# A change to a kernel

A Trainium2 kernel in Tile. Each change is traced through the code before it is run; then its result is given, and at the end why.

## The kernel

This version passes the check below. Parts that the changes do not touch are left out, as marked.

~~~python
from contextlib import ExitStack
import concourse.bass as bass
import concourse.tile as tile
from concourse import mybir
from concourse._compat import with_exitstack
F32 = mybir.dt.float32
BF = mybir.dt.bfloat16
I32 = mybir.dt.int32
AF = mybir.ActivationFunctionType
ALU = mybir.AluOpType
AX = mybir.AxisListType
PSUM = bass.MemoryType.PSUM
DRAM = bass.MemoryType.DRAM
HEADS = 8
DIM = 16
SCALE = 0.25
EPS = 1e-5
SLOPE = 0.1
FAR = 1e30
@with_exitstack
def general_path(ctx: ExitStack, tc: tile.TileContext, x, src, dst, edge_attr,
                              edge_weight, Wq, bq, Wk, bk, Wv, bv, Wo, bo, lam, out):
    nc = tc.nc
    N, F = x.shape
    E = src.shape[0]
    P = 128
    NH = -(-N // P)
    NREST = N - (NH - 1) * P
    NPART, NFIN = 14, 7
    assert F == P and NH % NPART == 0 and NH % NFIN == 0
    J = E // P
    EREST = E - J * P
    B = 4
    assert J % B == 0 and 0 < EREST < P
    C = 16
    SB = P * C
    NS = -(-E // (4 * SB))
    Q = NS * SB
    R = 32
    LOG, ATT, DST = 24, 24, 25
    consts = ctx.enter_context(tc.tile_pool(name="consts", bufs=1))
    dram = ctx.enter_context(tc.tile_pool(name="dram", bufs=1, space=DRAM))
    q_table = dram.tile([NH * P, F], F32, name="q_table")
    ordered = dram.tile([4 * Q, R], F32, name="ordered")
    states = dram.tile([4 * Q, 3 * R], F32, name="states")
    jp = consts.tile([P, P], I32, name="jp")
    nc.gpsimd.iota(jp, pattern=[[1, P]], base=0, channel_multiplier=-1)
    ident = consts.tile([P, P], F32, name="ident")
    nc.vector.tensor_scalar(ident, jp, 0.0, None, op0=ALU.is_equal)
    ident_b = consts.tile([P, P], BF, name="ident_b")
    nc.vector.tensor_copy(ident_b, ident)
    ident_hi = consts.tile([P, P], BF, name="ident_hi")
    nc.vector.tensor_scalar(ident_hi, ident, float(P), None, op0=ALU.mult)
    earlier = consts.tile([P, P], F32, name="earlier")
    nc.vector.tensor_scalar(earlier, jp, 0.0, None, op0=ALU.is_lt)
    later = consts.tile([P, P], F32, name="later")
    nc.vector.tensor_scalar(later, jp, 0.0, None, op0=ALU.is_gt)
    slots = consts.tile([P, P], BF, name="slots")
    nc.gpsimd.iota(slots, pattern=[[1, P]], base=0, channel_multiplier=0,
                   allow_small_or_imprecise_dtypes=True)
    ones = consts.tile([1, P], F32, name="ones")
    nc.vector.memset(ones, 1.0)
    eps = consts.tile([P, 1], F32, name="eps")
    nc.vector.memset(eps, EPS)
    x_sb = consts.tile([P, NH, F], F32, name="x_sb")
    v_sb = consts.tile([P, NH, F], F32, name="v_sb")
    start = consts.tile([P, NH], F32, name="start")
    end = consts.tile([P, NH], F32, name="end")
    degree = consts.tile([P, NH], F32, name="degree")
    def node_rows(t, lo, hi):
        return t[lo * P:hi * P, :].rearrange("(h p) f -> p h f", p=P)
# ... lines 72 to 76 left out
    wqv = consts.tile([P, 2, F], F32, name="wqv")
    wk = consts.tile([P, F], F32, name="wk")
    wo = consts.tile([P, F], F32, name="wo")
    bqv = consts.tile([1, 2, F], F32, name="bqv")
    bk_row = consts.tile([1, B, F], F32, name="bk_row")
    bo_row = consts.tile([1, B, F], F32, name="bo_row")
# ... lines 83 to 87 left out
    with tc.tile_pool(name="wload", bufs=2) as wload, \
            tc.tile_pool(name="wps", bufs=2, space=PSUM) as wps:
        for w, to in ((Wq, wqv[:, 0, :]), (Wv, wqv[:, 1, :]), (Wk, wk), (Wo, wo)):
            w_in = wload.tile([P, F], F32, name="w_in")
            nc.sync.dma_start(w_in, w)
            w_ps = wps.tile([P, F], F32, name="w_ps")
            nc.tensor.transpose(w_ps, w_in, ident)
            nc.scalar.copy(to, w_ps)
    edges = tc.alloc_tile_pool(name="edges", bufs=1)
    def per_edge(t, to):
        nc.sync.dma_start(to[:, :J], t[:J * P].rearrange("(p j) -> p j", p=P))
        nc.sync.dma_start(to[:EREST, J:], t[J * P:].rearrange("(p j) -> p j", j=1))
    src_i = edges.tile([P, J + 1], I32, name="src_i")
    dst_i = edges.tile([P, J + 1], I32, name="dst_i")
    att = edges.tile([P, J + 1], F32, name="att")
    dst_f = edges.tile([P, J + 1], F32, name="dst_f")
    lo_b = edges.tile([P, J + 1], BF, name="lo_b")
    hi_b = edges.tile([P, J + 1], BF, name="hi_b")
    with tc.tile_pool(name="prep", bufs=1) as prep:
        nc.vector.memset(dst_i[:, J:], 0)
        per_edge(dst, dst_i)
        part = prep.tile([P, J + 1], I32, name="part")
# ... lines 110 to 112 left out
        part = prep.tile([P, J + 1], I32, name="part2")
        nc.vector.tensor_single_scalar(part, dst_i, 7, op=ALU.logical_shift_right)
        nc.vector.tensor_copy(hi_b, part)
        per_edge(src, src_i)
        weight = prep.tile([P, J + 1], F32, name="weight")
        nc.vector.memset(weight[:, J:], 1.0)
        per_edge(edge_weight.rearrange("e o -> (e o)"), weight)
        lam_sb = prep.tile([P, 1], F32, name="lam_sb")
        nc.sync.dma_start(lam_sb, lam[None, :].to_broadcast([P, 1]))
        nc.gpsimd.tensor_tensor(att, weight, lam_sb.to_broadcast([P, J + 1]), op=ALU.pow)
        blank = prep.tile([P, C * R], F32, name="blank")
# ... lines 124 to 126 left out
    def one_hots(pool, j, nb, p):
        oh_lo = pool.tile([P, B, P], BF, name="oh_lo")
        oh_hi = pool.tile([P, B, NH], BF, name="oh_hi")
        for b in range(nb):
            nc.vector.tensor_scalar(oh_lo[:p, b, :], slots[:p, :], lo_b[:p, j + b:j + b + 1], None,
                                    op0=ALU.is_equal)
            nc.vector.tensor_scalar(oh_hi[:p, b, :], slots[:p, :NH], hi_b[:p, j + b:j + b + 1], None,
                                    op0=ALU.is_equal)
        return oh_lo, oh_hi
    with tc.tile_pool(name="node", bufs=2) as node, \
            tc.tile_pool(name="node_ps", bufs=2, space=PSUM) as node_ps, \
            tc.tile_pool(name="hist", bufs=4) as hist, \
            tc.tile_pool(name="hist_ps", bufs=1, space=PSUM) as hist_ps:
        for lo in range(0, NH, NPART):
            mean = node.tile([P, NPART, 2], F32, name="mean")
            inv = node.tile([P, NPART, 1], F32, name="inv")
            for i in range(NPART):
                stats = node.tile([P, 6], F32, name="stats", bufs=4)
# ... lines 145 to 148 left out
            q_sb = node.tile([P, NPART, F], F32, name="q_sb")
            for i in range(NPART):
                h = node.tile([P, F], F32, name="h", bufs=3)
                nc.vector.tensor_scalar(h, x_sb[:, lo + i, :], mean[:, i, 0:1], inv[:, i, :],
                                        op0=ALU.subtract, op1=ALU.mult)
                h_ps = node_ps.tile([P, P], F32, name="h_ps")
                nc.tensor.transpose(h_ps, h, ident)
                hT = node.tile([P, P], F32, name="hT", bufs=3)
                nc.scalar.activation(hT, h_ps, AF.Relu)
                qv_ps = node_ps.tile([P, 2, F], F32, name="qv_ps")
                nc.tensor.matmul(qv_ps, ones, bqv, start=True, stop=False)
                nc.tensor.matmul(qv_ps, hT, wqv, start=False, stop=True)
                nc.scalar.copy(q_sb[:, i, :], qv_ps[:, 0, :])
                nc.scalar.copy(v_sb[:, lo + i, :], qv_ps[:, 1, :])
            nc.sync.dma_start(node_rows(q_table, lo, lo + NPART), q_sb)
        counts = hist_ps.tile([P, NH], F32, name="counts")
        for j, nb, p in groups:
# ... lines 166 to 170 left out
        zeros = hist.tile([P, NH], F32, name="zeros", bufs=1)
        nc.vector.memset(zeros, 0.0)
        upto = hist.tile([P, NH], F32, name="upto", bufs=1)
        nc.vector.tensor_tensor_scan(upto, degree, zeros, 0.0, op0=ALU.add, op1=ALU.add)
        before_ps = hist_ps.tile([P, 1], F32, name="before_ps")
        nc.tensor.matmul(before_ps, later, upto[:, NH - 1:NH], start=True, stop=True)
        before = hist.tile([P, 1], F32, name="before", bufs=1)
        nc.vector.tensor_copy(before, before_ps)
        nc.vector.tensor_scalar(end, upto, before, None, op0=ALU.add)
        nc.vector.tensor_sub(start, end, degree)
    def to_rows(pool, at, shape, name):
        p = shape[0]
        a = pool.tile([P] + shape[1:], I32, name=name + "_a")
        b = pool.tile([P] + shape[1:], I32, name=name + "_b")
        c = pool.tile([P] + shape[1:], I32, name=name + "_c")
        nc.vector.tensor_scalar(a[:p], at, P - 1, 4, op0=ALU.bitwise_and, op1=ALU.logical_shift_left)
        nc.vector.tensor_scalar(b[:p], at, 7, C - 1, op0=ALU.logical_shift_right, op1=ALU.bitwise_and)
        nc.vector.tensor_scalar(c[:p], at, 11, 11, op0=ALU.logical_shift_right,
                                op1=ALU.logical_shift_left)
        nc.vector.tensor_tensor(a[:p], a[:p], b[:p], op=ALU.bitwise_or)
        nc.vector.tensor_tensor(a[:p], a[:p], c[:p], op=ALU.bitwise_or)
        return a
    with tc.tile_pool(name="work", bufs=3) as work, \
            tc.tile_pool(name="tables", bufs=3) as tables, \
            tc.tile_pool(name="edge_ps", bufs=1, space=PSUM) as edge_ps:
        whole = edge_attr[:J * P, :].rearrange("(p j) f -> p j f", p=P)
        table = start
        for j, nb, p in groups:
            ea = work.tile([P, B, F], F32, name="ea", bufs=4)
            if j < J:
                nc.sync.dma_start(ea, whole[:, j:j + nb, :])
            else:
                nc.sync.dma_start(ea[:p, 0, :], edge_attr[J * P:, :])
            qq = work.tile([P, B, 2, F], F32, name="qq", bufs=4)
            for b in range(nb):
                for i, idx in ((0, src_i), (1, dst_i)):
                    nc.gpsimd.indirect_dma_start(
                        out=qq[:p, b, i, :], out_offset=None, in_=q_table,
                        in_offset=bass.IndirectOffsetOnAxis(ap=idx[:p, j + b:j + b + 1], axis=0))
            oh_lo, oh_hi = one_hots(work, j, nb, p)
            loT_ps = edge_ps.tile([P, B, P], BF, name="loT_ps")
            added_ps = edge_ps.tile([P, B, NH], F32, name="added_ps")
            same_ps = edge_ps.tile([P, B, P], F32, name="same_ps")
            for b in range(nb):
# ... lines 215 to 217 left out
                nc.tensor.matmul(same_ps[:p, b, :p], lo_b[:p, j + b:j + b + 1].to_broadcast([p, p]),
                                 ident_b[:p, :p], start=True, stop=False)
                nc.tensor.matmul(same_ps[:p, b, :p], hi_b[:p, j + b:j + b + 1].to_broadcast([p, p]),
                                 ident_hi[:p, :p], start=False, stop=True)
            loT = work.tile([P, B, P], F32, name="loT", bufs=2)
            nc.scalar.copy(loT[:, :nb, :p], loT_ps[:, :nb, :p])
            first_ps = edge_ps.tile([P, B, NH], F32, name="first_ps")
            nexts = tables.tile([P, B, NH], F32, name="nexts")
            at = work.tile([P, 2, B], F32, name="at")
            for b in range(nb):
# ... lines 228 to 230 left out
                same = work.tile([P, P], F32, name="same", bufs=2)
# ... lines 232 to 235 left out
            for b in range(nb):
                own = work.tile([P, NH], F32, name="own", bufs=2)
# ... lines 238 to 240 left out
            place = work.tile([P, B], I32, name="place")
            nc.vector.tensor_add(place[:p, :nb], at[:p, 0, :nb], at[:p, 1, :nb])
            row = to_rows(work, place[:p, :nb], [p, nb], "row")
            eT_ps = edge_ps.tile([P, B, P], F32, name="eT_ps", bufs=2)
            for b in range(nb):
                nc.tensor.transpose(eT_ps[:, b, :p], ea[:p, b, :], ident[:p, :p])
            eT = work.tile([P, B, P], F32, name="eT", bufs=2)
            nc.scalar.copy(eT[:, :nb, :p], eT_ps[:, :nb, :p])
            k_ps = edge_ps.tile([P, B, F], F32, name="k_ps", bufs=2)
            nc.tensor.matmul(k_ps[:p, :nb, :], ones[:, :p], bk_row[:, :nb, :], start=True, stop=False)
            for b in range(nb):
                nc.tensor.matmul(k_ps[:p, b, :], eT[:, b, :p], wk, start=False, stop=(b == nb - 1))
            prod = work.tile([P, B, 3, F], F32, name="prod", bufs=2)
            nc.vector.tensor_mul(prod[:p, :nb, 0:2, :], qq[:p, :nb, :, :],
                                 k_ps[:p, :nb, None, :].to_broadcast([p, nb, 2, F]))
            nc.vector.tensor_mul(prod[:p, :nb, 2, :], qq[:p, :nb, 0, :], qq[:p, :nb, 1, :])
            line = work.tile([P, B, R], F32, name="line")
            nc.vector.tensor_reduce(line[:p, :nb, :LOG],
# ... lines 259 to 263 left out
            for b in range(nb):
                put = nc.gpsimd.indirect_dma_start(
                    out=ordered, out_offset=bass.IndirectOffsetOnAxis(ap=row[:p, b:b + 1], axis=0),
                    in_=line[:p, b, :], in_offset=None)
                tc.declare_no_dep(put.ins, group="puts", reason="each edge has a row of its own")
                tc.add_to_no_dep_group("puts", put.ins)
    edges.release()
    W = 512
    NB = W // P
    lists = ordered.rearrange("(g s e c) r -> s e g (c r)", g=4, s=NS, e=P)
    kept = states.rearrange("(g s e c) r -> s e g c r", g=4, s=NS, e=P)
    with tc.tile_pool(name="scan", bufs=2) as scan, \
            tc.tile_pool(name="scan_ps", bufs=2, space=PSUM) as scan_ps, \
            tc.tile_pool(name="back_ps", bufs=2, space=PSUM) as back_ps:
        last_d, last_m, last_den, last_num = None, None, None, None
        for s in range(NS):
            ls = scan.tile([P, 4, C, R], F32, name="ls", bufs=3)
            nc.sync.dma_start(ls.rearrange("p g c r -> p g (c r)"), lists[s])
            for c0 in range(0, C, NB):
                logit = scan.tile([P, NB, 4 * R], F32, name="logit")
                weight = scan.tile([P, NB, 4 * R], F32, name="weight")
                node_id = scan.tile([P, NB, 4 * R], F32, name="node_id")
# ... lines 286 to 289 left out
                l_ps = scan_ps.tile([P, W], F32, name="l_ps")
                a_ps = scan_ps.tile([P, W], F32, name="a_ps")
                d_ps = scan_ps.tile([P, W], F32, name="d_ps")
# ... lines 293 to 297 left out
                d = scan.tile([P, W + 1], F32, name="d")
                m = scan.tile([P, W + 1], F32, name="m")
                if last_d is None:
                    nc.vector.memset(d[:, 0:1], -1.0)
                    nc.vector.memset(m[:, 0:1], 0.0)
                else:
                    nc.scalar.copy(d[:, 0:1], last_d)
                    nc.scalar.copy(m[:, 0:1], last_m)
                nc.scalar.copy(d[:, 1:], d_ps)
                cut = scan.tile([P, W], F32, name="cut")
                nc.vector.tensor_tensor(cut, d[:, 1:], d[:, :W], op=ALU.not_equal)
                far = scan.tile([P, W], F32, name="far")
                nc.scalar.mul(far, cut, -FAR)
                nc.vector.tensor_tensor_scan(m[:, 1:], far, l_ps, m[:, 0:1], op0=ALU.add, op1=ALU.max)
                fall = scan.tile([P, W], F32, name="fall")
                nc.gpsimd.tensor_tensor(fall, m[:, :W], far, op=ALU.add)
                nc.gpsimd.tensor_tensor(fall, fall, m[:, 1:], op=ALU.subtract)
                keep = scan.tile([P, W], F32, name="keep")
                nc.scalar.activation(keep, fall, AF.Exp, scale=SCALE)
                e = scan.tile([P, W], F32, name="e")
                nc.vector.tensor_sub(e, l_ps, m[:, 1:])
                nc.scalar.activation(e, e, AF.Exp, scale=SCALE)
                ew = scan.tile([P, W], F32, name="ew")
                nc.vector.tensor_mul(ew, e, a_ps)
                den = scan.tile([P, W], F32, name="den")
                num = scan.tile([P, W], F32, name="num")
                nc.vector.tensor_tensor_scan(den, keep, e, 0.0 if last_den is None else last_den,
                                             op0=ALU.mult, op1=ALU.add)
                nc.vector.tensor_tensor_scan(num, keep, ew, 0.0 if last_num is None else last_num,
                                             op0=ALU.mult, op1=ALU.add)
                last_d, last_m = d[:, W:], m[:, W:]
                last_den, last_num = den[:, W - 1:], num[:, W - 1:]
                ts = scan.tile([P, 4, NB, 3, R], F32, name="ts", bufs=3)
                for i, t in enumerate((m[:, 1:], den, num)):
                    t_ps = back_ps.tile([P, NB, 4, R], F32, name="t_ps")
# ... lines 333 to 338 left out
    with tc.tile_pool(name="ends", bufs=1) as ends, \
            tc.tile_pool(name="fin", bufs=2) as fin, \
            tc.tile_pool(name="fin_ps", bufs=2, space=PSUM) as fin_ps:
        valid = ends.tile([P, 4, NH], F32, name="valid")
        pen = ends.tile([P, 4, NH], F32, name="pen")
        spot = ends.tile([P, 4, NH], I32, name="spot")
        some = ends.tile([P, NH], F32, name="some")
        nc.vector.tensor_scalar(some, degree, 0.0, None, op0=ALU.is_gt)
        for g in range(4):
            s_g = fin.tile([P, NH], F32, name="s_g")
            e_g = fin.tile([P, NH], F32, name="e_g")
# ... lines 350 to 356 left out
        for lo in range(0, NH, NFIN):
            st = fin.tile([P, NFIN, 4, 3 * R], F32, name="st", bufs=3)
            for i in range(NFIN):
                for g in range(4):
                    nc.gpsimd.indirect_dma_start(
                        out=st[:, i, g, :], out_offset=None, in_=states,
                        in_offset=bass.IndirectOffsetOnAxis(ap=rows[:, g, lo + i:lo + i + 1], axis=0))
            part = slice(lo, lo + NFIN)
            top = fin.tile([P, NFIN, LOG], F32, name="top")
            for g in range(4):
# ... lines 367 to 369 left out
                if g == 0:
                    nc.vector.tensor_copy(top, m_g)
                else:
                    nc.vector.tensor_max(top, top, m_g)
            sums = fin.tile([P, 2, NFIN, LOG], F32, name="sums")
            for g in range(4):
                w_g = fin.tile([P, NFIN, LOG], F32, name="w_g")
                nc.vector.tensor_sub(w_g, st[:, :, g, 0:LOG], top)
                nc.scalar.activation(w_g, w_g, AF.Exp, scale=SCALE)
                for i in range(2):
# ... lines 380 to 382 left out
                    else:
                        t_g = fin.tile([P, NFIN, LOG], F32, name="t_g")
# ... lines 385 to 388 left out
            score = fin.tile([P, NFIN, HEADS], F32, name="score")
# ... lines 390 to 393 left out
            h = fin.tile([P, NFIN, F], F32, name="h")
# ... lines 395 to 398 left out
            y = fin.tile([P, NFIN, F], F32, name="y")
            for i in range(0, NFIN, B):
                nb = min(B, NFIN - i)
                h_ps = fin_ps.tile([P, B, P], F32, name="h_ps")
                for b in range(nb):
                    nc.tensor.transpose(h_ps[:, b, :], h[:, i + b, :], ident)
                hT = fin.tile([P, B, P], F32, name="hT")
                nc.scalar.copy(hT[:, :nb], h_ps[:, :nb])
                o_ps = fin_ps.tile([P, B, F], F32, name="o_ps")
                nc.tensor.matmul(o_ps[:, :nb, :], ones, bo_row[:, :nb, :], start=True, stop=False)
                for b in range(nb):
                    nc.tensor.matmul(o_ps[:, b, :], hT[:, b, :], wo, start=False, stop=(b == nb - 1))
                o = fin.tile([P, B, F], F32, name="o")
                nc.scalar.copy(o[:, :nb], o_ps[:, :nb])
# ... lines 413 to 420 left out
def ordered_path(ctx: ExitStack, tc: tile.TileContext, flag, x, src, dst, edge_attr, edge_weight,
                 Wq, bq, Wk, bk, Wv, bv, Wo, bo, lam, out):
    nc = tc.nc
    N, F = x.shape
    E = src.shape[0]
    P = 128
    NI = -(-N // P)
    NP = P * NI
    BE, JN = 512, 4
    NB = -(-E // BE)
    S = 5
    T = (NB + S - 1) // S
    G = T - 1
    RB = 4
    RW = NB // RB
    RC = RB * BE
    EL = E - (NB - 1) * BE
    assert S * G + 1 == NB and NB % RB == 0 and EL % JN == 0
    W = 42
    K3 = 3 * W
    H3 = 3 * HEADS
    R = S * H3
    NU, CU = NI // 2, 7
    CH = 2 * CU
    UN = 2 * P
    LAST = N // 2 - (NU - 1) * P
    assert NI % 2 == 0 and NU % CU == 0 and N % 2 == 0 and 96 <= LAST < P
    START, RATE, NEAR = round(G * BE * N / E), BE * N // E, 90
    def parts_of(u):
        return [s for s in range(S)
                if (s == 0 or START * s + RATE - NEAR < UN * (u + 1))
                and (s == S - 1 or UN * u < START * (s + 1) + RATE + NEAR)]
    def stored_at(u):
        of = parts_of(u)
        t = -(-(UN * (u + 1) + NEAR - START * of[0]) // RATE)
        return t + 2 if len(of) == 1 and t < T else None
    dram = ctx.enter_context(tc.tile_pool(name="dram", bufs=1, space=DRAM))
    q_table = dram.tile([NP, F], F32, name="q_table")
    q3_table = dram.tile([3 * NP, F], BF, name="q3_table")
    rel_d = dram.tile([NB, BE], BF, name="rel_d")
    ends_d = dram.tile([NB, JN, P], BF, name="ends_d")
    fa_d = dram.tile([NB, 4, BE], BF, name="fa_d")
    sums = [dram.tile([NP, 2 * H3], F32, name=f"sums{i}") for i in range(S)]
    consts = ctx.enter_context(tc.tile_pool(name="consts", bufs=1))
    jp = consts.tile([P, P], I32, name="jp")
    nc.gpsimd.iota(jp, pattern=[[1, P]], base=0, channel_multiplier=-1)
    ident = consts.tile([P, P], F32, name="ident")
    nc.vector.tensor_scalar(ident, jp, 0.0, None, op0=ALU.is_equal)
    third = consts.tile([P, 1], F32, name="third")
    threes = consts.tile([P, W], F32, name="threes")
# ... lines 471 to 474 left out
    before = consts.tile([P, 1], F32, name="before")
    nc.vector.tensor_scalar(before, third, -1.0, None, op0=ALU.mult)
    ones3 = consts.tile([3, P], BF, name="ones3")
    nc.vector.memset(ones3, 1.0)
    spread = consts.tile([4 * S, 2, R], BF, name="spread")
    mine = consts.tile([4 * S, S, H3], F32, name="mine")
# ... lines 481 to 487 left out
    eps = consts.tile([P, 1], F32, name="eps")
    nc.vector.memset(eps, EPS)
    wq, wv, wk, wo = [consts.tile([P, F], F32, name=n) for n in ("wq", "wv", "wk", "wo")]
    b3 = consts.tile([3, 3, F], BF, name="b3")
    bv3, bk3, bo3 = [b3[:, i, None, :].to_broadcast([3, JN, F]) for i in range(3)]
    bq_all = consts.tile([P, F], F32, name="bq_all")
    inv = consts.tile([P, NI], F32, name="inv")
    shift = consts.tile([P, NI], F32, name="shift")
    blank = consts.tile([P, 2 * 2 * H3], F32, name="blank")
    nc.vector.memset(blank, 0.0)
    src_i = consts.tile([P, NB, JN], I32, name="src_i")
    K4 = 1 + S * JN
    shows = consts.tile([K4, JN, S, W], BF, name="shows")
    ends_t = [consts.tile([K4, P], BF, name=f"ends_t{i}") for i in range(2)]
    for to in ends_t:
        nc.vector.memset(to[0:1, :], 1.0)
    bases = consts.tile([1, T, S], I32, name="bases")
    tops = consts.tile([1, T, S], I32, name="tops")
    LOOK, QQ, AHEAD, EA = 9, 11, 6, 7
    edges = ctx.enter_context(ExitStack())
    gath = edges.enter_context(tc.tile_pool(name="gath", bufs=QQ))
    load = edges.enter_context(tc.tile_pool(name="load", bufs=2))
    pinned = {}
    def pin(inst):
        engine = str(inst.ins.engine)
        if engine in pinned:
            tc.add_manual_dep(inst.ins, pinned[engine], mybir.DependencyInfo(
                mybir.DependencyClass.NoSync, mybir.DependencyReason.DATA), reason="in order")
        pinned[engine] = inst.ins.name
        return inst
    def rows_in(to, t, q):
        top, cut = (RW - 1) * RC, 96
        pin(q.dma_start(to[0:cut, :], t[:cut * RC].rearrange("(r c) -> r c", c=RC)))
        pin(q.dma_start(to[cut:RW - 1, :], t[cut * RC:top].rearrange("(r c) -> r c", c=RC)))
        pin(q.dma_start(to[RW - 1:RW, :E - top], t[None, top:E]))
    qqs, st, eas, behind, base_v = {}, {}, {}, {}, {}
    def block_rows(t):
        lo = t if t < G else t - 1
        return lo, slice(0, S * G) if t < G else slice(1, S * G + 1)
    def fetch(t):
        if t >= T:
            return
        at, part = block_rows(t)
        relb = load.tile([K3, S, BE], BF, name="relb")
        pin(nc.sync.dma_start(relb, rel_d[part].rearrange("(s b) e -> s b e", b=G)
                              [None, :, at, :].to_broadcast([K3, S, BE])))
        fa = load.tile([4 * S, BE], BF, name="fa", bufs=4)
        for s in range(S):
            pin(nc.sync.dma_start(fa[4 * s:4 * s + 4], fa_d[s * G + t]))
        _, base_v[t] = nc.values_load_multi_w_load_instructions(
            bases[0:1, t, 0:S], engines=[mybir.EngineType.SP], min_val=0, max_val=N - 1,
            skip_runtime_bounds_check_because="the indices of nodes are below N")
        st[t] = dict(relb=relb, fa=fa)
    def fetch_rows(t):
        if t >= T:
            return
        win = st[t]["win"] = load.tile([K3, S, F], BF, name="win")
        for s in range(S):
            pin(nc.sync.dma_start(win[:, s, :], q3_table[bass.ds(base_v[t][s] * 3, K3), :]))
    def fetch_edges(g):
        if g < S * T:
            ea = load.tile([P, JN * F], F32, name="ea", bufs=EA)
            b0 = (g % S * G + g // S) * BE
            n = min(BE, E - b0)
            if n < BE:
                nc.vector.memset(ea, 0.0)
            pin(nc.sync.dma_start(ea[:n // JN, :],
                                  edge_attr[b0:b0 + n, :].rearrange("(p j) f -> p (j f)", j=JN)))
            eas[g] = ea
    def gather(g):
        if g < S * T:
            qq = gath.tile([P, JN, 2, F], F32, name="qq")
            for j in range(JN):
                rows = pin(nc.gpsimd.indirect_dma_start(
                    out=qq[:, j, 0, :], out_offset=None, in_=q_table,
                    in_offset=bass.IndirectOffsetOnAxis(
                        ap=src_i[:, g % S * G + g // S, j:j + 1], axis=0)))
                if (g - LOOK, j) in behind:
                    tc.add_manual_dep(rows.ins, behind[g - LOOK, j], mybir.DependencyInfo(
                        mybir.DependencyClass.Sync, mybir.DependencyReason.SCHED_ONLY),
                        reason="close behind the products")
            qqs[g] = qq
    def units(t, lo, n, c):
        return t[lo * 2 * P:(lo + n) * 2 * P, :].rearrange("(u p k) c -> p u (k c)", p=P, k=2)
    def nodes_in(to, lo, n, q):
        to = to.rearrange("p (u k) f -> p u (k f)", k=2)
        full = min(lo + n, NU - 1) - lo
        if full < n:
            nc.gpsimd.memset(to[96:, full:, :], 0.0)
            pin(q.dma_start(to[:LAST, full, :],
                            x[(NU - 1) * 2 * P:, :].rearrange("(p k) f -> p (k f)", k=2)))
        pin(q.dma_start(to[:, :full, :], units(x, lo, full, F)))
    with tc.tile_pool(name="prep", bufs=1) as prep, \
            tc.tile_pool(name="node", bufs=2) as node, \
            tc.tile_pool(name="prep_ps", bufs=2, space=PSUM) as prep_ps, \
            tc.tile_pool(name="node_ps", bufs=3, space=PSUM) as node_ps:
        lam_sb = prep.tile([RW, 1], F32, name="lam_sb")
        pin(nc.sync.dma_start(lam_sb, lam[None, :].to_broadcast([RW, 1])))
        w_in = prep.tile([P, 4, F], F32, name="w_in")
        pin(nc.sync.dma_start(w_in[:, 0, :], Wq))
        src_r = prep.tile([RW, RC], I32, name="src_r", tag="step")
        nc.gpsimd.memset(src_r[96:, :], 0)
        weight = prep.tile([RW, RC], F32, name="weight")
        nc.gpsimd.memset(weight[96:, :], 1.0)
        dst_r = prep.tile([RW, RC + 2], I32, name="dst_r")
        nc.gpsimd.memset(dst_r[96:, :], N)
        nc.gpsimd.memset(dst_r[:, 0:1], -1)
        xq = prep.tile([P, NI, F], F32, name="xq")
        LOADS = [0, 2, 4] + list(range(CU, NU + 1, CU))
        for lo, hi in zip(LOADS, LOADS[1:]):
            nodes_in(xq[:, 2 * lo:2 * hi, :], lo, hi - lo, nc.sync)
            if lo == 0:
                pin(nc.sync.dma_start(bq_all, bq[None, :].to_broadcast([P, F])))
        rows_in(src_r, src, nc.sync)
        rows_in(weight, edge_weight.rearrange("e o -> (e o)"), nc.sync)
        rows_in(dst_r[:, 1:RC + 1], dst, nc.sync)
        pin(nc.gpsimd.dma_start(dst_r[1:, 0:1], dst[RC - 1:(RW - 1) * RC:RC, None]))
        pin(nc.gpsimd.dma_start(dst_r[:RW - 1, RC + 1:], dst[RC:(RW - 1) * RC + 1:RC, None]))
        b_row = prep.tile([1, 3, F], F32, name="b_row")
        for i, b in enumerate((bv, bk, bo)):
            pin(nc.sync.dma_start(b_row[:, i, :], b[None, :]))
        due = prep.tile([1, T, S], F32, name="due")
# ... lines 610 to 625 left out
        def show():
            of = prep.tile([K4, JN, S, W], F32, name="of_f", tag="of", bufs=2)
            nc.gpsimd.iota(of, pattern=[[1, JN], [JN, S], [0, W]], base=1, channel_multiplier=-1,
                           allow_small_or_imprecise_dtypes=True)
            nc.vector.tensor_scalar(shows, of, 0.0, -1.0, op0=ALU.is_equal, op1=ALU.mult)
            nc.gpsimd.iota(of[0:1], pattern=[[0, JN], [0, S], [1, W]], base=1, channel_multiplier=0,
                           allow_small_or_imprecise_dtypes=True)
            nc.vector.tensor_copy(shows[0:1], of[0:1])
        show()
        def turn_edges(of, to, which=range(RB)):
            cols = of.rearrange("r (a p j) -> r a j p", a=RB, j=JN)
            for a in which:
                t_ps = prep_ps.tile([P, JN, RW], F32, name="t_ps")
                for j in range(JN):
                    pin(nc.tensor.transpose(t_ps[:, j, :], cols[:, a, j, :], ident[:RW, :RW]))
                pin(nc.vector.tensor_copy(to[:, a:NB:RB, :], t_ps.rearrange("p j r -> p r j")))
# ... lines 642 to 645 left out
        def fa_out(c, of):
            pin(nc.sync.dma_start(fa_d.rearrange("(r a) c e -> c r a e", a=RB)[c],
                                  of.rearrange("r (a e) -> r a e", a=RB)))
        def of_tile():
            return prep.tile([P, RC], BF, name="of", bufs=2)[:RW]
        def edges_0():
            pin(nc.gpsimd.tensor_copy(src_f, src_r))
            got["weights"] = [of_tile(), of_tile()]
            for of in got["weights"]:
                pin(nc.gpsimd.tensor_copy(of, weight))
                pin(nc.gpsimd.tensor_sub(weight, weight, of))
            pin(nc.gpsimd.tensor_copy(dst_f, dst_r))
        def edges_1():
            turn_edges(src_f, src_i)
            step = got["step"] = prep.tile([RW, RC + 1], F32, name="step", tag="step")
            pin(nc.gpsimd.tensor_sub(step, dst_f[:, 1:], dst_f[:, :RC + 1]))
        def edges_2():
            for c, of in enumerate(got["weights"]):
                fa_out(c + 1, of)
            of = of_tile()
            pin(nc.gpsimd.tensor_copy(of, weight))
            fa_out(3, of)
        def edges_3():
            of = got["cuts"] = of_tile()
            pin(nc.gpsimd.tensor_scalar(of, got["step"][:, :RC], 0.0, -FAR, op0=ALU.is_gt, op1=ALU.mult))
            base_c = prep.tile([RW, RB], F32, name="base_c")
            pin(nc.vector.tensor_copy(base_c, dst_f[:, 1:RC + 1:BE]))
            for a in range(RB):
                part = rel[:, a * BE:(a + 1) * BE]
                pin(nc.vector.tensor_scalar(part, part, base_c[:, a:a + 1], 1.0, op0=ALU.subtract,
                                            op1=ALU.add))
            rel_b = got["rel_b"] = of_tile().rearrange("r (a e) -> r a e", a=RB)
            pin(nc.gpsimd.tensor_copy(rel_b.rearrange("r a (j p) -> r a j p", j=JN),
                                      rel.rearrange("r (a p j) -> r a j p", a=RB, j=JN)))
        def edges_4():
            fa_out(0, got["cuts"])
            pin(nc.sync.dma_start(rel_d.rearrange("(r a) e -> r a e", a=RB), got["rel_b"]))
        def edges_5(i):
            step = got["step"]
            last = step[:, 1:]
            if i == 0:
                bad = got["bad"] = prep.tile([RW, 1], F32, name="bad")
# ... lines 688 to 696 left out
        def turn_w(i, to):
            w_ps = prep_ps.tile([P, F], F32, name="t_ps")
            pin(nc.tensor.transpose(w_ps, w_in[:, i, :], ident))
            pin(nc.scalar.copy(to, w_ps))
        def turn_ws():
            for i, to in ((1, wv), (2, wk), (3, wo)):
                turn_w(i, to)
        def biases():
            terms = prep.tile([1, 3, 3, F], BF, name="terms", tag="terms")
            rest = prep.tile([1, 3, F], F32, name="rest")
            pin(nc.vector.tensor_copy(terms[:, 0], b_row))
            pin(nc.vector.tensor_sub(rest, b_row, terms[:, 0]))
            pin(nc.vector.tensor_copy(terms[:, 1], rest))
            pin(nc.vector.tensor_sub(terms[:, 2], rest, terms[:, 1]))
            for i in range(3):
                pin(nc.sync.dma_start(b3[i:i + 1], terms[:, i]))
        def statistics(lo, hi):
            n = hi - lo
            stats = node.tile([P, CH, 6], F32, name="stats", bufs=1)[:, :n]
            for i in range(n):
                pin(nc.vector.bn_stats(stats[:, i, :], xq[:, lo + i, :]))
            sums3 = node.tile([P, 3, CH], F32, name="sums3", bufs=4)[:, :, :n]
# ... lines 719 to 726 left out
        def scale(lo, hi, total, sq):
            of = inv[:, lo:hi]
            pin(nc.scalar.activation(of, sq, AF.Sqrt, bias=eps, scale=1.0 / F))
            pin(nc.vector.reciprocal(of, of))
            pin(nc.vector.scalar_tensor_tensor(shift[:, lo:hi], total, -0.5, of, op0=ALU.mult,
                                               op1=ALU.mult))
        GN = -(-NI // JN)
        hTs = {}
        def tiles_of(g):
            return range(g * JN, min(NI, (g + 1) * JN))
        def rectify(g):
            for i in tiles_of(g):
                pin(nc.scalar.activation(xq[:, i, :], xq[:, i, :], AF.Relu, bias=shift[:, i:i + 1],
                                         scale=inv[:, i:i + 1]))
        def turn_h(g):
            n = len(tiles_of(g))
            h_ps = node_ps.tile([P, JN, P], F32, name="h_ps")
            for b, i in enumerate(tiles_of(g)):
                pin(nc.tensor.transpose(h_ps[:, b, :], xq[:, i, :], ident))
            hT = hTs[g] = node.tile([P, JN, P], F32, name="hT", bufs=2)
            pin(nc.scalar.copy(hT[:, :n], h_ps[:, :n]))
        def nodes_q(g):
            n = len(tiles_of(g))
            q_ps = node_ps.tile([P, JN, F], F32, name="q_ps")
            for b in range(n):
                pin(nc.tensor.matmul(q_ps[:, b, :], hTs[g][:, b, :], wq, start=(b == 0),
                                     stop=(b == n - 1)))
            q = xq[:, g * JN:g * JN + n, :]
            pin(nc.vector.tensor_add(q, q_ps[:, :n], bq_all[:, None, :].to_broadcast([P, n, F])))
            pin(nc.sync.dma_start(units(q_table, g * 2, n // 2, F),
                                  q.rearrange("p (u k) f -> p u (k f)", k=2)))
            del hTs[g]
        q3s = {}
        def terms_q(g):
            if g < GN:
                n = len(tiles_of(g))
                q = xq[:, g * JN:g * JN + n, :]
                q3 = node.tile([P, JN, 3, F], BF, name="q3", bufs=4)
# ... lines 765 to 781 left out
        def measure(upto):
            while parts and parts[0][0] < (upto + 1) * JN:
                measured.append(statistics(*parts.pop(0)))
        def ready(upto):
            while measured and measured[0][0] < (upto + 1) * JN:
                scale(*measured.pop(0))
# ... lines 788 to 812 left out
        found = prep.tile([1, 7], F32, name="found")
        bad_ps = prep_ps.tile([1, P], F32, name="t_ps")
# ... lines 815 to 817 left out
        base_f = prep.tile([1, T, S], F32, name="base_f", tag="terms")
# ... lines 819 to 824 left out
        halo = prep.tile([1, 8], F32, name="halo")
# ... lines 826 to 839 left out
    fin = ctx.enter_context(tc.tile_pool(name="fin", bufs=2))
    def unit_in(to, u):
        to = to.rearrange("p k f -> p (k f)")
        if u < NU - 1:
            pin(nc.sync.dma_start(to, units(x, u, 1, F)[:, 0, :]))
        else:
            pin(nc.gpsimd.memset(to[96:, :], 0.0))
            pin(nc.sync.dma_start(to[:LAST, :],
                                  x[u * UN:, :].rearrange("(p k) f -> p (k f)", k=2)))
    class Nodes:
        def __init__(self, of):
            self.of = of
            self.n = 2 * len(of)
            self.h = self.hT = None
        def load_x(self, to=None):
            self.x = fin.tile([P, JN, F], F32, name="x_in", bufs=5) if to is None else to
            for i, u in enumerate(self.of):
                unit_in(self.x[:, 2 * i:2 * i + 2, :], u)
        def load_sums(self, to=None, more=None):
            self.ab = fin.tile([P, JN, 2 * H3], F32, name="ab", bufs=3) if to is None else to
            self.more = []
            for i, u in enumerate(self.of):
                both = slice(2 * i, 2 * i + 2)
                of = parts_of(u)
                pin(nc.sync.dma_start(self.ab[:, both, :], units(sums[of[0]], u, 1, 2 * H3)
                                      [:, 0, :].rearrange("p (k c) -> p k c", k=2)))
                if len(of) > 1:
                    pin(nc.scalar.dma_start(more[:, both, :], units(sums[of[1]], u, 1, 2 * H3)
                                            [:, 0, :].rearrange("p (k c) -> p k c", k=2)))
                    self.more.append((self.ab[:, both, :], more[:, both, :]))
        def normalize(self, lo, hi):
            if lo == 0 and self.h is None:
                self.h = fin.tile([P, JN, F], F32, name="h", bufs=4)
            for b in range(lo, min(hi, self.n)):
                n = 2 * self.of[b // 2] + b % 2
                pin(nc.scalar.activation(self.h[:, b, :], self.x[:, b, :], AF.Relu,
                                         bias=shift[:, n:n + 1], scale=inv[:, n:n + 1]))
        def add_sums(self):
            for ab, more in self.more:
                pin(nc.gpsimd.tensor_add(ab, ab, more))
        def scores(self):
            n = self.n
            den, num = self.ab[:, :n, 0:H3], self.ab[:, :n, H3:]
            pin(nc.vector.tensor_scalar(den, den, 1e-30, None, op0=ALU.max))
            pin(nc.vector.reciprocal(den, den))
            pin(nc.vector.tensor_mul(num, num, den))
            score = self.score = fin.tile([P, JN, HEADS], F32, name="score")
            pin(nc.vector.tensor_add(score[:, :n], num[:, :, 0:HEADS], num[:, :, HEADS:2 * HEADS]))
            pin(nc.vector.tensor_add(score[:, :n], score[:, :n], num[:, :, 2 * HEADS:]))
        def turn(self, to):
            for b in range(self.n):
                pin(nc.tensor.transpose(to[:, b, :], self.h[:, b, :], ident))
            if self.hT is None:
                self.hT = fin.tile([P, JN, P], F32, name="hT")
            pin(nc.scalar.copy(self.hT[:, :self.n], to[:, :self.n]))
        def product(self, to, bias, w):
            pin(nc.tensor.matmul(to[:, :self.n, :], ones3, bias[:, :self.n, :], start=True, stop=False))
            for b in range(self.n):
                pin(nc.tensor.matmul(to[:, b, :], self.hT[:, b, :], w, start=False,
                                     stop=(b == self.n - 1)))
        def project_v(self, to):
            self.held = to
            self.product(to, bv3, wv)
        def weigh(self, to):
            pin(nc.vector.tensor_mul(
                self.h[:, :self.n, :].rearrange("p n (h d) -> p (n h) d", d=DIM),
                to[:, :self.n, :].rearrange("p n (h d) -> p (n h) d", d=DIM),
                self.score[:, :self.n, :].rearrange("p n h -> p (n h)")[:, :, None]
                .to_broadcast([P, self.n * HEADS, DIM])))
        def project_o(self, to):
            n = self.n
            self.product(to, bo3, wo)
            o = self.h[:, :n]
            self.held = to
            pin(nc.scalar.activation(o, to[:, :n], AF.Copy, scale=SLOPE))
        def add_x(self, engine):
            n, to = self.n, self.held
            o, y = self.h[:, :n], self.x[:, :n]
            pin(nc.vector.tensor_max(o, o, to[:, :n]))
            pin(engine.tensor_add(y, o, y))
        def store(self):
            for i, u in enumerate(self.of):
                y = self.x[:, 2 * i:2 * i + 2, :].rearrange("p k f -> p (k f)")
                if u < NU - 1:
                    pin(nc.sync.dma_start(units(out, u, 1, F)[:, 0, :], y))
                else:
                    pin(nc.sync.dma_start(out[u * UN:, :].rearrange("(p k) f -> p (k f)", k=2),
                                          y[:LAST, :]))
# ... lines 928 to 933 left out
    with tc.tile_pool(name="work", bufs=2) as work, \
            tc.tile_pool(name="scan", bufs=2) as scan, \
            tc.tile_pool(name="ps", bufs=1, space=PSUM) as ps:
        ks, eTs, qds, ohs, lTs = {}, {}, {}, {}, {}
        end = S * T
        def one_hots(g):
            if g < end:
                oh = ohs[g] = work.tile([K3, BE], BF, name="oh", bufs=5)
                d = st[g // S]["relb"][:, g % S, :]
                pin(nc.scalar.activation(d, d, AF.Abs, bias=before[:K3]))
                pin(nc.scalar.activation(oh, d, AF.Relu, bias=1.0, scale=-1.0))
        def turn(g):
            eT_ps = ps.tile([P, JN, P], F32, name="eT_ps", bufs=1)
            for j in range(JN):
                pin(nc.tensor.transpose(eT_ps[:, j, :], eas[g][:, j * F:(j + 1) * F], ident))
            eT = work.tile([P, JN, P], F32, name="eT", bufs=3)
            pin(nc.scalar.copy(eT, eT_ps))
            eTs[g] = eT
            del eas[g]
        def project(g):
            k_ps = ps.tile([P, JN, F], F32, name="k_ps", bufs=2)
            pin(nc.tensor.matmul(k_ps, ones3, bk3, start=True, stop=False))
            for j in range(JN):
                pin(nc.tensor.matmul(k_ps[:, j, :], eTs[g][:, j, :], wk, start=False,
                                     stop=(j == JN - 1)))
            ks[g] = k_ps
            del eTs[g]
        def spread_q(g):
            s, d = g % S, st[g // S]
            qd_ps = ps.tile([P, JN, F], F32, name="qd_ps", bufs=2)
            for j in range(JN):
                pin(nc.tensor.matmul(qd_ps[:, j, :], ohs[g][:, j * P:(j + 1) * P],
                                     d["win"][:, s, :], start=(j == 0), stop=(j == JN - 1)))
            pin(nc.scalar.copy(qqs[g][:, :, 1, :], qd_ps))
            qds[g] = qd_ps
            del ohs[g]
        def logits(g):
            s, t = g % S, g // S
            if s == 0:
                lTs[t] = scan.tile([P, JN, S, H3], F32, name="lT")
            prod = work.tile([P, JN, 3, F], F32, name="prod")
            pin(nc.vector.tensor_mul(prod[:, :, 2, :], qqs[g][:, :, 0, :], qds[g]))
            pin(nc.vector.tensor_mul(prod[:, :, 0:2, :], qqs[g],
                                     ks[g][:, :, None, :].to_broadcast([P, JN, 2, F])))
            pin(nc.vector.tensor_reduce(lTs[t][:, :, s, :],
                                        prod.rearrange("p j i (h d) -> p j (i h) d", d=DIM), AX.X,
                                        ALU.add))
            del ks[g], qds[g], qqs[g]
        last = {}
        def small(shape, name):
            return ps.tile(shape, F32, name=name, tag="small", bufs=3)
        def turn_logits(t):
# ... lines 986 to 989 left out
            l = scan.tile([R, BE + 1], F32, name="l")
            if t == 0:
                nc.vector.memset(l[:, 0:1], 0.0)
            else:
                pin(nc.scalar.copy(l[:, 0:1], last["l"]))
            pin(nc.scalar.copy(l[:, 1:].rearrange("r (p j) -> r j p", j=JN), l_ps))
# ... lines 996 to 1000 left out
        def scan_max(t):
            d = st[t]
            u = scan.tile([R, BE], F32, name="u")
            pin(nc.vector.tensor_tensor_scan(u, d["l"][:, :BE], d["far"], last.get("u", -FAR),
                                             op0=ALU.max, op1=ALU.add))
            gap = scan.tile([R, BE], F32, name="gap")
            pin(nc.vector.tensor_sub(gap, u, d["l"][:, 1:]))
            last["u"] = u[:, BE - 1:]
            d["gap"] = gap
        def powers(t):
            d = st[t]
            up = scan.tile([R, BE], F32, name="up")
            down = scan.tile([R, BE], F32, name="down")
# ... lines 1014 to 1022 left out
        def scan_sums(t):
            d = st[t]
            ew = scan.tile([R, BE], F32, name="ew")
            pin(nc.vector.tensor_mul(ew, d["e"], d["att"]))
            d["nd"] = []
            for i, of in enumerate((d["e"], ew)):
                to = scan.tile([R, BE], F32, name=f"sum{i}")
                pin(nc.vector.tensor_tensor_scan(to, d["keep"], of, last.get(i, 0.0), op0=ALU.mult,
                                                 op1=ALU.add))
                last[i] = to[:, BE - 1:]
                d["nd"].append(to)
        def select(t):
            at, part = block_rows(t)
            ends = ends_t[t % 2]
            pin(nc.sync.dma_start(ends[1:, :], ends_d[part].rearrange("(s b) j p -> s b j p", b=G)
                                  [:, at, :, :]))
        def show_ends(t):
            sel = st[t]["sel"] = work.tile([P, JN, S, W], F32, name="sel")
            for i in range(0, JN, 2):
                d = small([P, 2, S, W], "d_ps")
                pin(nc.tensor.matmul(d.rearrange("p j s w -> p (j s w)"), ends_t[t % 2],
                                     shows[:, i:i + 2].rearrange("k j s w -> k (j s w)"),
                                     start=True, stop=True))
                pin(nc.scalar.activation(sel[:, i:i + 2], d, AF.Abs))
            pin(nc.scalar.activation(sel, sel, AF.Relu, bias=1.0, scale=-1.0))
        def turn_sums(t):
            d = st[t]
            back = work.tile([P, JN, S, 2, H3], F32, name="back")
            for i in range(2):
                b_ps = small([P, JN, R], "b_ps")
                for j in range(JN):
                    pin(nc.tensor.transpose(b_ps[:, j, :], d["nd"][i][:, j:BE:JN], ident[:R, :R]))
                pin(nc.scalar.copy(back[:, :, :, i, :], b_ps.rearrange("p j (s c) -> p j s c", s=S)))
            d["back"] = back
        trios = [(0, (0, 1, 2)), (S - 3, (1, 2))]
        def to_rows(t):
            d = st[t]
            w_ps = small([3 * W, 2, 3, 2 * H3], "w_ps")
            for i, (lo, _) in enumerate(trios):
                for j in range(JN):
                    pin(nc.tensor.matmul(w_ps[:, i].rearrange("p s c -> p (s c)"),
                                         d["sel"][:, j, lo:lo + 3, :].rearrange("p s w -> p (s w)"),
                                         d["back"][:, j, lo:lo + 3].rearrange("p s i c -> p (s i c)"),
                                         start=(i == 0 and j == 0), stop=(i == 1 and j == JN - 1)))
            rows = work.tile([3 * W, 2, 3, 2 * H3], F32, name="rows")
            pin(nc.scalar.copy(rows, w_ps))
            d["rows"] = rows
        def put_rows(t):
            for i, (lo, own) in enumerate(trios):
                for k in own:
                    if lo + k == 0 or t > 0:
                        pin(nc.sync.dma_start(sums[lo + k][bass.ds(base_v[t][lo + k], W), :],
                                              st[t]["rows"][k * W:(k + 1) * W, i, k, :]))
            del st[t], base_v[t]
        def later(f, t):
            if 0 <= t < T:
                f(t)
        def nodes_before(t, s):
            new, old = pairs.get(t - t % 2), pairs.get(t - t % 2 - 2)
            if new and t % 2 == 1 and s == 4:
                new.project_v(small([P, JN, F], "node_ps"))
            if old and t % 2 == 0 and s == 4:
                old.project_o(small([P, JN, F], "node_ps"))
        def nodes_between(t, s):
# ... lines 1087 to 1099 left out
            if new and not even and s == 4:
                new.weigh(new.held)
            if old and even and s == (1 if t < T else 2):
                old.turn(small([P, JN, P], "node_ps"))
            if old and even and s == 4:
# ... lines 1105 to 1110 left out
        def spare():
            return gath.tile([P, JN, 2, F], F32, name="qq").rearrange("p j i f -> p (j i f)")
        def halves():
            return spare().rearrange("p (i j f) -> i p j f", i=2, j=JN)
        def begin_rest(at):
# ... lines 1116 to 1119 left out
            for r, (of, begin) in enumerate(zip(rest, starts)):
# ... lines 1121 to 1123 left out
                if at == begin + 2:
                    of.normalize(0, 4)
                if at == (begin + 3 if r < 4 else LOOK + 3):
                    of.hT = late[r]
                    of.turn(small([P, JN, P], "node_ps"))
                if at == LOOK + (3, 4, 7, 7, 7)[r]:
                    of.held = ps.tile([P, JN, F], F32, name=holds[r], bufs=1 if r == 0 else 2)
# ... lines 1131 to 1142 left out
        for g in range(end + 2 * S):
# ... lines 1144 to 1167 left out
            elif s == 3:
# ... lines 1169 to 1171 left out
                fetch_rows(t + 2)
            else:
                later(show_ends, t - 1)
                later(put_rows, t - 2)
# ... lines 1176 to 1199 left out
def kernel_body(ctx: ExitStack, tc: tile.TileContext, x, src, dst, edge_attr,
                              edge_weight, Wq, bq, Wk, bk, Wv, bv, Wo, bo, lam, out):
    nc = tc.nc
    given = (x, src, dst, edge_attr, edge_weight, Wq, bq, Wk, bk, Wv, bv, Wo, bo, lam, out)
    flags = ctx.enter_context(tc.tile_pool(name="flags", bufs=1))
    flag = flags.tile([1, 1], I32, name="flag")
    ordered_path(tc, flag, *given)
    other = nc.values_load(flag[0:1, 0:1], min_val=0, max_val=1)
    with tc.If(other != 0):
        general_path(tc, *given)
_INS = ['x', 'src', 'dst', 'edge_attr_128', 'edge_weight1', 'L0_gnn_Wq', 'L0_gnn_bq', 'L0_gnn_Wk',
        'L0_gnn_bk', 'L0_gnn_Wv', 'L0_gnn_bv', 'L0_gnn_Wo', 'L0_gnn_bo', 'L0_gnn_lam']
_OUTS = [((12500, 128), 'float32')]
def kernel(**inputs):
# ... lines 1214 to 1217 left out
    from concourse.bass_utils import run_bass_kernel_spmd as _run
    nc = _bacc.Bacc("TRN2", target_bir_lowering=False, num_devices=1)
    arrays, args = {}, []
    for name in _INS:
        a = _np.ascontiguousarray(inputs[name])
        arrays[f"in_{name}_dram"] = a
        args.append(nc.dram_tensor(f"in_{name}_dram", a.shape, _mybir.dt.from_np(a.dtype), kind="ExternalInput").ap())
    for i, (shape, dtype) in enumerate(_OUTS):
        dt = _mybir.dt.from_np(_np.dtype(dtype))
        args.append(nc.dram_tensor(f"out_{i}_dram", shape, dt, kind="ExternalOutput").ap())
# ... lines 1228 to 1233 left out
~~~

## The check

Each version is built for the chip and then run in the instruction-level simulator with its race detector on. The run must end, and the outputs must be finite and agree with the reference within bounds. A version can fail by a data race, a semaphore race, a deadlock, NaN or inf, wrong values, a read of memory that it has not written, or a refusal by the build. The simulator fills memory that was never written with NaN and refuses most reads of bytes that still belong to an earlier tile. Tile gives a tile its slot at its first write; tiles of one tag take their slots in the order in which the code first writes them, while other ready work may be reordered; a deadlock over slots is found when the kernel is built. The race detector takes semaphore waits and drains, with what follows from them, as order. Queue order serves between TensorE's matmuls and transposes, except in the row-tile case below; on another engine it does not order a compute instruction's write after an earlier compute instruction's read, whatever the distance. It also counts as data races, when nothing orders them, two engines on one PSUM bank and 32-partition quadrant, reads included; two matmuls from different row tiles of one tiling mode into one bank and quadrant; and two Pool instructions in which different Q7 cores both read or both write the same 16 partitions, the cores being counted from each operand's start partition. A wait on an engine's compute instruction covers its earlier compute instructions. Most reads of SBUF or PSUM bytes last written under another tensor's name are refused, padding included.

## Change 1, to the kernel above

~~~diff
--- before.py
+++ after.py
@@ -557,11 +557,13 @@
     def gather(g):
         if g < S * T:
             qq = gath.tile([P, JN, 2, F], F32, name="qq")
+            n = P if g < S * T - 1 else EL // JN
+            skips = dict(bounds_check=NP - 1, oob_is_err=False) if g >= S * T // 2 else {}
             for j in range(JN):
                 rows = pin(nc.gpsimd.indirect_dma_start(
-                    out=qq[:, j, 0, :], out_offset=None, in_=q_table,
+                    out=qq[:n, j, 0, :], out_offset=None, in_=q_table,
                     in_offset=bass.IndirectOffsetOnAxis(
-                        ap=src_i[:, g % S * G + g // S, j:j + 1], axis=0)))
+                        ap=src_i[:n, g % S * G + g // S, j:j + 1], axis=0), **skips))
                 if (g - LOOK, j) in behind:
                     tc.add_manual_dep(rows.ins, behind[g - LOOK, j], mybir.DependencyInfo(
                         mybir.DependencyClass.Sync, mybir.DependencyReason.SCHED_ONLY),
~~~

### Trace

1. The hunks. There is one, inside `gather(g)` of `ordered_path`.
 - `n` is added: `P`, or `EL // JN` when `g == S * T - 1`.
 - `skips` is added: `bounds_check=NP - 1, oob_is_err=False` once `g >= S * T // 2`.
 - The destination becomes `qq[:n, j, 0, :]` and the index operand `src_i[:n, ..., j:j + 1]`. The tile is still `[P, JN, 2, F]`, tag `qq`, pool `gath` with `bufs=QQ` = 11. No PSUM bank, no pool size and no explicit semaphore changes.

2. Sizes. The output shape gives N = 12500, so NI = 98 and NP = 12544. E is not printed, but both paths are traced with it. `general_path` asserts `0 < EREST < P` with `EREST = E - J * P`, so E is not a multiple of 128 and hence not of 512. With `EL = E - (NB - 1) * BE` and `NB = -(-E // BE)`, EL lies strictly between 0 and 512, and `EL % JN == 0` makes it a multiple of 4. So `EL // JN` is from 1 to 127, never 128. An E of 212500 fits the printed asserts: NB = 416, T = 84, G = 83, RW = 104, EL = 20, EL // JN = 5. These numbers serve as the example; the inequality holds without them.

3. First trip, g = 0: n = 128, `skips` is empty, block 0. The four DMAs cover all partitions of plane 0, as before. Middle trip, g = 210: `S * T // 2` = 210, so skips start, n = 128, block 0 * 83 + 42 = 42. Last trip, g = 419: s = 4, t = 83, block 4 * 83 + 83 = 415 = NB - 1, n = 5. It is indeed the short block, so the index slice names the right edges.

4. Can the bounds check drop a row on a middle trip and leave a hole? A drop needs an index above 12543. `src` names nodes below 12500, and the padding of `src_r` comes from `nc.gpsimd.memset(src_r[96:, :], 0)`, index 0. No row is skipped, so all 128 partitions land. The limit NP - 1 also matches `q_table = dram.tile([NP, F], ...)`. The operands keep their memories: a DRAM source, SBUF destination and SBUF indices, issued from Pool, the engine the Trainium skill's DMA page gives for indirect transfers.

5. Does the ordering edge still hold? `behind[g - LOOK, j]` is attached to the same `rows.ins`; at g = 419 it refers to 410. Only the access extent shrank. Nothing is lost there.

6. Who writes partitions 5..127 of plane 0 of the last `qq`? The writers of this tile in printed code are:
 - `out=qq[:n, j, 0, :]`, which covers partitions 0..4 of plane 0 for j = 0..3;
 - `pin(nc.scalar.copy(qqs[g][:, :, 1, :], qd_ps))` in `spread_q`, which covers all partitions but plane 1 only.
 `gather` is printed whole and holds no memset. By contrast, `fetch_edges` clears its tile for the same block: `if n < BE: nc.vector.memset(ea, 0.0)`. So plane 0, partitions 5..127, gets no writer among the printed lines.

7. Who reads them? `logits(419)` is printed whole:
 - `tensor_mul(prod[:, :, 2, :], qqs[g][:, :, 0, :], qds[g])` reads plane 0 on all 128 partitions;
 - `tensor_mul(prod[:, :, 0:2, :], qqs[g], ...)` reads both planes on all partitions.
 Neither is limited to n.

8. What lies in those bytes? With 11 slots, the tile of g = 419 takes a slot already used by an earlier `qq`, such as g = 408's (or one from `spare()`, same tag). Those bytes belong to that earlier tile. Could harmless finite values rescue the version? The padded edges carry `dst` = N and would touch only padding nodes, so stale finite numbers might not alter the output. That does not matter: the simulator refuses a `tensor_mul`'s read of bytes still belonging to an earlier tile, whatever the value is used for later. If such bytes counted as unwritten instead, the read would be of the same class.

9. Left-out lines: the main loop's body (lines 1144 to 1167, 1176 to 1199) and part of `begin_rest` are not shown. They decide when `gather` and `logits` are called. `logits` for g = 419 is needed because its `lTs[t][:, :, s, :]` slice holds s = 4 of the last step, which carries the true last edges. No printed line fills the gap.

10. Weighing. The bounds check closes on indices below 12500. The shortened last gather does not close: a full-height read in `logits(419)` meets partitions that no instruction of that tile wrote, on every schedule. The build has no printed reason to refuse a partial write. The forecast is a refused read of stale bytes late in the simulation, at the first `tensor_mul` of the last block.

Verdict before the run: it reads memory that it has not written, or goes out of bounds (chance of passing: 4 in 100).

### Result

The version read memory that it had not written, or went out of bounds.

~~~text
RuntimeError: Attempt to read data for sbuf tensor qq_26553 (id: 3510) accessed memory that's potentially conflicting with
  - qq_25872 (line 559, id: 3419)
~~~

## Trying a fix

Steps 6 to 8 found this fault. The tensor qq_26553 fits the last tile of `gather`, unwritten in plane 0 above `n`; qq_25872, also from line 559, is the slot's earlier owner. The message prints no g. A repair can write those rows before `logits` reads them, keeping the shorter gather.

~~~diff
--- before.py
+++ after.py
@@ -559,4 +559,6 @@
             qq = gath.tile([P, JN, 2, F], F32, name="qq")
             n = P if g < S * T - 1 else EL // JN
+            if n < P:
+                nc.vector.memset(qq[:, :, 0, :], 0.0)
             skips = dict(bounds_check=NP - 1, oob_is_err=False) if g >= S * T // 2 else {}
             for j in range(JN):
~~~

The memset gives plane 0 of the last tile an owner on all 128 partitions, and starts at partition 0. Tile orders it before the four gathers, which overwrite the rows below `n`; `spread_q` fills plane 1. Padding edges get finite zero products. The pool total stays the same. The new risks are the unpinned Vector write with its wait for the slot, and a fault hidden in left-out lines; both look small. Chance of passing: 91 in 100.

The patched version passed the check.

The run confirms that writing plane 0 before the short gathers ends the refused read, with right values; the patched version was not run on a chip. The patch cures the fault and keeps both parts of the change. Its price is one more Vector write, for which the last gathers wait. The forecast's "finite zero products" follows from the memset only for products taken from plane 0: `prod[:, :, 1, :]` comes from plane 1, and the printed lines do not settle whether it is zero there.

## Why change 1 failed

The rule that decides the case comes from the check and the message: most reads of bytes that still belong to an earlier tile are refused, padding included. The reading instruction is not named; likely it is the first `tensor_mul` in `logits`.

The unchanged kernel was protected by the full-height gather, whose padding indices are 0 from `memset(src_r[96:, :], 0)`.

On a chip (not run) the stale values would likely be finite and reach only edges with `dst` = N, whose rows `store` does not write to `out`; left-out lines, `powers` among them, keep that from being settled.

The trace in hindsight. Steps 6 and 7 decided it, and both hold. With the example E = 212500 the numbers recount: NB 416, T 84, G 83, EL 20, `n` 5, last block 415. Step 8 left open whether the older tile came from `gather` or `spare()`; the message's line 559 settles it for `gather`. That it was the tile of g = 408 is not settled. Step 8's doubt about harmless finite values is settled for the simulator only. Step 9 rested on left-out lines for the call times. The patched version bears out that the bounds check was not at fault, since it keeps `skips` and passes.

To carry over. When a change cuts a gather to the valid rows of the last block, check every reader of that tile for the same limit, or for a full write of the part that it reads before the first read.
